# A change to a kernel

A Trainium2 kernel in Tile. Each change is traced through the code before it is run; then its result is given, and at the end why.

## The inputs

From the reference program:

~~~python
kernel_name = 'mk_seq_preln_d1_jaxref_r4_6e9f82'
~~~

The reference program's inputs, by name, type and shape:

~~~text
L0_attn_u: float32 [4, 2048, 256]
L0_attn_W_in: float32 [1024, 256]
L0_attn_b_in: float32 [1024]
L0_attn_W_x: float32 [48, 512]
L0_attn_b_x: float32 [48]
L0_attn_W_dt: float32 [512, 16]
L0_attn_b_dt: float32 [512]
L0_attn_A_log: float32 [512, 16]
L0_attn_D: float32 [512]
L0_attn_W_out: float32 [256, 512]
L0_attn_b_out: float32 [256]
L0_ffn_Wg: float32 [4, 256]
L0_ffn_bg: float32 [4]
L0_ffn_Wi: float32 [1024, 256]
L0_ffn_Wo: float32 [256, 1024]
L0_ffn_A: float32 [4, 4, 256]
L0_ffn_B: float32 [4, 1024, 4]
~~~

## The kernel

This version passes the check below.

~~~python
from contextlib import ExitStack
import concourse.bass as bass
import concourse.tile as tile
from concourse import mybir
from concourse.masks import make_identity
from concourse._compat import with_exitstack
F32 = mybir.dt.float32
AF = mybir.ActivationFunctionType
ALU = mybir.AluOpType
AX = mybir.AxisListType
P = 128
TC = 512
NJ = TC // P
EPS = 1e-5
class InOrder:
    def __init__(self, tc, engine):
        self._tc, self._engine = tc, engine
    def __getattr__(self, name):
        f = getattr(self._engine, name)
        def call(*args, **kwargs):
            return self._tc.keep_in_program_order(f(*args, **kwargs))
        return call
class Step:
    def __init__(self, engine, cost, emit, after=(), takes=0, gives=0, locks=False, unlocks=False):
        self.engine, self.cost, self.emit = engine, cost, emit
        self.after, self.takes, self.gives = list(after), takes, gives
        self.locks, self.unlocks = locks, unlocks
        self.end = None
class Pacer:
    LATENCY = 0.2
    MARGIN = 0.5
    MOST = 0.8
    BEGIN = {"pe": 0.7, "act": 0.3, "pool": 0.5, "sp": 0.0}
    END = {"pe": 2.2, "act": 1.5, "pool": 2.5, "sp": 99.0}
    def __init__(self, banks):
        self.now = dict.fromkeys(("pe", "act", "dve", "pool", "sp"), 0.0)
        self.banks = [0.0] * banks
        self.threads, self.locked, self.quiet = [], False, False
    def add(self, steps, first=False):
        for a, b in zip(steps, steps[1:]):
            if not b.after:
                b.after = [a]
        self.threads.insert(0 if first else len(self.threads), list(steps))
        return steps
    def start(self, x):
        if any(y.end is None for y in x.after) or x.takes > len(self.banks) or (x.locks and self.locked):
            return None
        t = self.now[x.engine]
        for y in x.after:
            t = max(t, y.end + (self.LATENCY if y.engine != x.engine else 0))
        if x.takes:
            t = max(t, sorted(self.banks)[x.takes - 1] + self.LATENCY)
        return t
    def write(self, x):
        t = self.start(x)
        assert t is not None
        x.emit()
        x.end = self.now[x.engine] = t + x.cost
        self.banks = sorted(self.banks)[x.takes :] + [x.end] * x.gives
        self.locked = (self.locked or x.locks) and not x.unlocks
        return x
    def run(self, engine, cost, emit, after=()):
        return self.write(Step(engine, cost, emit, [y for y in after if y is not None]))
    def heads(self, thread):
        seen = {}
        for x in thread:
            seen.setdefault(x.engine, x)
            if len(seen) == len(self.now):
                break
        return list(seen.values())
    def fill(self):
        begin = self.now["dve"]
        again = True
        while again:
            again = False
            for thread in self.threads:
                for x in self.heads(thread):
                    if (x.engine != "dve" or self.fits(x, begin)) and self.ready(x):
                        self.write(x)
                        thread.remove(x)
                        again = True
                        break
                if again:
                    break
        self.threads = [t for t in self.threads if t]
    def fits(self, x, begin):
        v = self.now["dve"]
        return v == begin or v + x.cost <= begin + self.MOST
    def ready(self, x):
        t = self.start(x)
        if t is None:
            return False
        v = self.now["dve"]
        if self.quiet and x.engine == "act" and x.cost > self.MOST:
            return False
        if x.engine == "dve":
            t = max([y.end for y in x.after if y.engine != "dve"], default=0.0)
            return t + self.LATENCY + self.MARGIN <= v
        return t <= v + self.BEGIN[x.engine] and (t + x.cost <= v + self.END[x.engine] or t <= v - 0.5)
    def force(self, last):
        while last.end is None:
            need, todo = set(), [last]
            while todo:
                x = todo.pop()
                if x.end is None and x not in need:
                    need.add(x)
                    todo += x.after
                    for t in self.threads:
                        if x in t:
                            todo += [y for y in t[: t.index(x)] if y.engine == x.engine]
            heads = [(x, t) for t in self.threads for x in self.heads(t) if self.start(x) is not None]
            x, thread = min(
                [h for h in heads if h[0] in need] or heads, key=lambda h: self.start(h[0])
            )
            self.write(x)
            thread.remove(x)
            self.threads = [t for t in self.threads if t]
@with_exitstack
def ssm_moe_layer_kernel(
    ctx: ExitStack,
    tc: tile.TileContext,
    u: bass.AP,
    w_inT: bass.AP,
    b_in: bass.AP,
    w_xT: bass.AP,
    b_x: bass.AP,
    w_dtT: bass.AP,
    b_dt: bass.AP,
    a_log: bass.AP,
    d_skip: bass.AP,
    w_outT: bass.AP,
    b_out: bass.AP,
    wgaT: bass.AP,
    bg: bass.AP,
    wiT: bass.AP,
    woT: bass.AP,
    bmT: bass.AP,
    out: bass.AP,
):
    nc = tc.nc
    B, T, DM = u.shape
    DI2 = w_inT.shape[1]
    DI = DI2 // 2
    R = w_dtT.shape[0]
    NX = w_xT.shape[1]
    N = (NX - R) // 2
    E = bg.shape[1]
    ER = bmT.shape[0]
    LR = ER // E
    F = wiT.shape[1]
    KM = DM // P
    ND = DI // P
    NF = F // P
    TOPK = 2
    NN = 2
    NG = N // NN
    ND2 = 2
    NH = ND // ND2
    CPB = T // TC
    NCHUNK = B * CPB
    BANKS = 3
    const = ctx.enter_context(tc.tile_pool(name="const", bufs=1))
    chunk = ctx.enter_context(tc.tile_pool(name="chunk", bufs=2))
    scanp = ctx.enter_context(tc.tile_pool(name="scanp", bufs=4))
    work = ctx.enter_context(tc.tile_pool(name="work", bufs=2))
    wide = ctx.enter_context(tc.tile_pool(name="wide", bufs=1))
    small = ctx.enter_context(tc.tile_pool(name="small", bufs=2))
    scratch = ctx.enter_context(tc.tile_pool(name="scratch", bufs=3, space=bass.MemoryType.DRAM))
    ps_y = ctx.enter_context(tc.tile_pool(name="ps_y", bufs=1, space=bass.MemoryType.PSUM))
    ps_a = ctx.enter_context(tc.tile_pool(name="ps_a", bufs=3, space=bass.MemoryType.PSUM))
    ps = ctx.enter_context(tc.tile_pool(name="ps", bufs=BANKS, space=bass.MemoryType.PSUM))
    u_flat = u.flatten_outer_dims()
    out_flat = out.flatten_outer_dims()
    def load_u(c, tag):
        t = chunk.tile([P, NJ, DM], F32, tag=tag, name=f"{tag}_{c}", bufs=1 if tag == "ua" else 2)
        nc.sync.dma_start(t, u_flat[c * TC : (c + 1) * TC, :].rearrange("(j p) d -> p j d", p=P))
        return t
    us = {0: load_u(0, "ua")}
    def resident(shape, src, name):
        t = const.tile(shape, F32, tag=name, name=name)
        nc.sync.dma_start(t, src)
        return t
    w_in_sb = const.tile([P, KM, DI2], F32, tag="w_in_sb", name="w_in_sb")
    w_in_k = w_inT.rearrange("(k p) m -> p k m", p=P)
    nc.sync.dma_start(w_in_sb[:, :, :DI], w_in_k[:, :, :DI])
    XROWS = ((0, 0), (R, R), (2 * R, 0), (3 * R, R + N))
    w_x_sb = const.tile([P, ND, NX + R], F32, tag="w_x_sb", name="w_x_sb")
    for dst, src in XROWS:
        nc.sync.dma_start(
            w_x_sb[:, :, dst : dst + R], w_xT.rearrange("(k p) m -> p k m", p=P)[:, :, src : src + R]
        )
    b_x_sb = const.tile([NX + R, 1], F32, tag="b_x_sb", name="b_x_sb")
    w_dt_sb = const.tile([32 * 2, DI], F32, tag="w_dt_sb", name="w_dt_sb")
    for dst, src in XROWS:
        nc.sync.dma_start(b_x_sb[dst : dst + R, :], b_x[src : src + R, :])
    for r in range(2):
        nc.sync.dma_start(w_dt_sb[32 * r : 32 * r + R, :], w_dtT)
    b_in_sb = resident([P, DI2 // P], b_in, "b_in_sb")
    b_dt_sb = resident([P, ND], b_dt, "b_dt_sb")
    a_sb = resident([P, ND, N], a_log, "a_sb")
    d_sb = resident([P, ND], d_skip, "d_sb")
    nc.sync.dma_start(w_in_sb[:, :, DI:], w_in_k[:, :, DI:])
    w_out_sb = resident([P, ND, DM], w_outT.rearrange("(k p) m -> p k m", p=P), "w_out_sb")
    b_out_sb = resident([P, DM], b_out.partition_broadcast(P), "b_out_sb")
    wga_sb = resident([P, KM, E + ER], wgaT.rearrange("(k p) m -> p k m", p=P), "wga_sb")
    bg_sb = resident([P, E], bg.partition_broadcast(P), "bg_sb")
    wi_sb = resident([P, KM, F], wiT.rearrange("(k p) m -> p k m", p=P), "wi_sb")
    wo_sb = resident([P, NF, DM], woT.rearrange("(k p) m -> p k m", p=P), "wo_sb")
    bm_sb = const.tile([32 * TOPK, F], F32, tag="bm_sb", name="bm_sb")
    for s in range(TOPK):
        nc.sync.dma_start(bm_sb[32 * s : 32 * s + ER, :], bmT)
    ident = const.tile([P, P], F32, tag="ident", name="ident")
    make_identity(nc, ident)
    mhalf = const.tile([P, NJ], F32, tag="mhalf", name="mhalf")
    nc.gpsimd.memset(mhalf, -0.5)
    lower = const.tile([P, E, E], F32, tag="lower", name="lower")
    nc.gpsimd.memset(lower, 0.0)
    for i in range(1, E):
        nc.gpsimd.memset(lower[:, i, 0:i], 1.0)
    lowm = const.tile([P, NJ, 32 * TOPK], F32, tag="lowm", name="lowm")
    nc.gpsimd.memset(lowm, 0.0)
    carry = const.tile([P, ND, N], F32, tag="carry", name="carry")
    def mm_tile(name):
        return ps.tile([P, TC], F32, tag="mm", name=name)
    pe, act, dve, pool = (InOrder(tc, e) for e in (nc.tensor, nc.scalar, nc.vector, nc.gpsimd))
    pacer = Pacer(BANKS)
    st = {}
    wc_sb = const.tile([P, KM, NX + R], F32, tag="wc_sb", name="wc_sb")
    bc_sb = const.tile([NX + R, 1], F32, tag="bc_sb", name="bc_sb")
    def join_x():
        w_d = wide.tile([P, ND, KM, P], F32, tag="x2T", name="w_d")
        for m in range(ND):
            pm = mm_tile(f"pw_{m}")
            for k in range(KM):
                pe.transpose(pm[:, k * P : (k + 1) * P], w_in_sb[:, k, m * P : (m + 1) * P], ident)
            dve.tensor_copy(w_d[:, m].rearrange("p k q -> p (k q)"), pm[:, : KM * P])
        pm = mm_tile("pwc")
        for k in range(KM):
            for m in range(ND):
                pe.matmul(
                    pm[:, k * P : k * P + NX + R], lhsT=w_d[:, m, k, :], rhs=w_x_sb[:, m, :],
                    start=(m == 0), stop=(m == ND - 1),
                )
        dve.tensor_copy(wc_sb, pm[:, : KM * P].rearrange("p (k q) -> p k q", k=KM)[:, :, : NX + R])
        pm = mm_tile("pbc")
        for m in range(ND):
            pe.matmul(
                pm[: NX + R, 0:1], lhsT=w_x_sb[:, m, :], rhs=b_in_sb[:, m : m + 1],
                start=(m == 0), stop=(m == ND - 1),
            )
        dve.tensor_tensor(bc_sb, pm[: NX + R, 0:1], b_x_sb, ALU.add)
    def layernorm_T(src, dst, name, then=None):
        q = {}
        def stats(j):
            if j == 0:
                q["mv"] = small.tile([P, NJ, 2], F32, tag=f"mv{name[0]}", name=f"mv_{name}")
            x = small.tile([P, 6], F32, tag="st", name=f"st_{name}_{j}")
            dve.bn_stats(x, src()[:, j, :])
            dve.bn_aggr(q["mv"][:, j, :], x)
        def rstd():
            ve = small.tile([P, NJ], F32, tag="ve", name=f"ve_{name}")
            q["rstd"] = small.tile([P, NJ], F32, tag="rstd", name=f"rstd_{name}")
            q["nmr"] = small.tile([P, NJ], F32, tag="nmr", name=f"nmr_{name}")
            pool.tensor_scalar_add(ve, q["mv"][:, :, 1], EPS)
            pool.tensor_tensor(q["rstd"], ve, mhalf, ALU.pow)
            pool.tensor_tensor(ve, q["mv"][:, :, 0], q["rstd"], ALU.mult)
            pool.tensor_scalar_mul(q["nmr"], ve, -1.0)
        def norm(j):
            q["xn", j] = work.tile([P, DM], F32, tag=f"xn{j}", name=f"xn_{name}_{j}", bufs=1)
            act.activation(
                q["xn", j], src()[:, j, :], AF.Identity,
                scale=q["rstd"][:, j : j + 1], bias=q["nmr"][:, j : j + 1],
            )
        def turn(k):
            q["pt", k] = mm_tile(f"pt_{name}_{k}")
            for j in range(NJ):
                pe.transpose(
                    q["pt", k][:, j * P : (j + 1) * P], q["xn", j][:, k * P : (k + 1) * P], ident
                )
        def out_(k):
            act.copy(dst()[:, k, :], q["pt", k])
        steps = [Step("dve", 0.54, lambda j=j: stats(j)) for j in range(NJ)]
        steps += [Step("pool", 1.75, rstd)]
        steps += [Step("act", 0.5, lambda j=j: norm(j), locks=j == 0) for j in range(NJ)]
        norms = steps[-1]
        turns = [
            Step("pe", 0.45, lambda k=k: turn(k), after=[norms], takes=1, unlocks=k == KM - 1)
            for k in range(KM)
        ]
        outs = [Step("act", 0.5, lambda k=k: out_(k), after=[turns[k]], gives=1) for k in range(KM)]
        if then:
            steps.append(then)
        return steps + turns + outs
    def front_norm(c):
        def load():
            if c + 1 < NCHUNK:
                us[c + 1] = load_u(c + 1, "ua")
        return layernorm_T(lambda: us[c], lambda: st[c]["xnT"], f"a{c}", Step("sp", 5.0, load))
    def front(c, norm, taken=()):
        s = st[c] = {"y": {}}
        q = {}
        s["xnT"] = chunk.tile([P, KM, TC], F32, tag="xnT", name=f"xnT_{c}", bufs=1)
        def p_in(mw):
            pm = q["in", mw] = mm_tile(f"pin_{c}_{mw}")
            for k in range(KM):
                pe.matmul(
                    pm, lhsT=w_in_sb[:, k, mw * P : (mw + 1) * P], rhs=s["xnT"][:, k, :],
                    start=(k == 0), stop=(k == KM - 1),
                )
        def hold(k):
            if k not in s:
                s[k] = chunk.tile([P, ND, TC], F32, tag=k, name=f"{k}_{c}")
            return s[k]
        def a_in(dst, m, mw):
            act.activation(hold(dst)[:, m, :], q["in", mw], AF.Identity, bias=b_in_sb[:, mw : mw + 1])
        def p_dbc():
            pm = q["dbc"] = mm_tile(f"pdbc_{c}")
            for k in range(KM):
                pe.matmul(
                    pm[: NX + R, :], lhsT=wc_sb[:, k, :], rhs=s["xnT"][:, k, :],
                    start=(k == 0), stop=(k == KM - 1),
                )
        def a_dbc():
            s["dbc"] = work.tile([NX + R, TC], F32, tag="dbc", name=f"dbc_{c}", bufs=1)
            act.activation(s["dbc"], q["dbc"][: NX + R, :], AF.Identity, bias=bc_sb)
            s["bc"] = scratch.tile([2 * N, TC], F32, tag="bc", name=f"bc_{c}")
            for h in range(2):
                nc.sync.dma_start(
                    s["bc"][h * N : (h + 1) * N, :], s["dbc"][32 * h + R : 32 * h + R + N, :]
                )
        def p_dt(m):
            for i in range(2):
                r = slice(32 * i, 32 * i + R)
                pm = q["dt", m + i] = mm_tile(f"pdt_{c}_{m + i}")
                pe.matmul(
                    pm, lhsT=w_dt_sb[r, (m + i) * P : (m + i + 1) * P], rhs=s["dbc"][r, :],
                    start=True, stop=True,
                )
        def a_dt(m):
            act.activation(
                hold("delta")[:, m, :], q["dt", m], AF.Identity, bias=b_dt_sb[:, m : m + 1]
            )
        s["soft"] = Step("act", 0.0, None)
        def softplus():
            s["soft"].end = pacer.now["act"]
            act.activation(s["delta"], s["delta"], AF.Softplus)
        def xdt(m):
            pool.tensor_tensor(hold("xdt")[:, m, :], s["delta"][:, m, :], s["xT"][:, m, :], ALU.mult)
        def silu():
            act.activation(s["g"], s["g"], AF.Silu)
        steps = list(norm)
        ln = steps[-1]
        for x in steps[-2 * KM :]:
            x.after += taken
        steps.append(Step("pe", 1.75, p_dbc, after=[ln], takes=1))
        steps.append(Step("act", 0.57, a_dbc, gives=1))
        dbc = steps[-1]
        dts, ins = [], []
        for m in range(0, ND, 2):
            dts.append(Step("pe", 1.1, lambda m=m: p_dt(m), after=[dbc], takes=2))
            for i in range(2):
                dts.append(Step("act", 0.57, lambda m=m + i: a_dt(m), after=[dts[-1]], gives=1))
        soft = Step("act", 4.5, softplus, after=[dts[-1]])
        for m in range(ND):
            ins.append(Step("pe", 1.75, lambda m=m: p_in(m), after=[ln], takes=1))
            ins.append(Step("act", 0.57, lambda m=m: a_in("xT", m, m), after=[ins[-1]], gives=1))
        steps += dts + [soft] + ins if c == 0 else ins + dts + [soft]
        xdts = [
            Step("pool", 1.27, lambda m=m: xdt(m), after=[soft, ins[2 * m + 1]]) for m in range(ND)
        ]
        steps += xdts
        gate = []
        for m in range(ND):
            gate.append(Step("pe", 1.75, lambda m=m: p_in(ND + m), after=[ln], takes=1))
            gate.append(Step("act", 0.57, lambda m=m: a_in("g", m, ND + m), gives=1))
        gate.append(Step("act", 4.4, silu))
        return steps, gate, dbc, xdts
    def open_y(c, d):
        s = st[c]
        q = {}
        def scale():
            q["xd"] = work.tile([P, TC], F32, tag="xd", name=f"xd_{c}_{d}", bufs=1)
            act.activation(q["xd"], s["xT"][:, d, :], AF.Copy, scale=d_sb[:, d : d + 1])
        def turn():
            y = s["y"][d] = ps_y.tile([P, NJ, P], F32, tag=f"y{d % ND2}", name=f"y{d}_{c}")
            for j in range(NJ):
                pe.matmul(
                    y[:, j, :], lhsT=q["xd"][:, j * P : (j + 1) * P], rhs=ident, is_transpose=True,
                    start=(j == 0), stop=False, skip_group_check=True,
                )
        return scale, turn
    def close_y(c, d):
        s = st[c]
        q = {}
        def copy():
            q["yt"] = work.tile([P, NJ, P], F32, tag="yt", name=f"yt_{c}_{d}")
            act.copy(q["yt"], s["y"][d])
        def turn():
            q["pm"] = mm_tile(f"py_{c}_{d}")
            for j in range(NJ):
                pe.transpose(q["pm"][:, j * P : (j + 1) * P], q["yt"][:, j, :], ident)
        def gate():
            dve.tensor_tensor(s["g"][:, d, :], s["g"][:, d, :], q["pm"], ALU.mult)
        return copy, Step("pe", 0.45, turn, takes=1), Step("dve", 0.6, gate, gives=1)
    def tail(c):
        s = st[c]
        q = {}
        def p_out(h, j):
            if j == 0:
                q["po", h] = mm_tile(f"po_{c}_{h}")
            for k in range(ND):
                t = (2 * h + j) * P
                pe.matmul(
                    q["po", h][:, j * DM : (j + 1) * DM], lhsT=s["g"][:, k, t : t + P], rhs=w_out_sb[:, k, :],
                    start=(k == 0), stop=(k == ND - 1),
                )
        def add(h):
            uh = s["u"][:, 2 * h : 2 * h + 2, :].rearrange("p j d -> p (j d)")
            dve.tensor_tensor(uh, uh, q["po", h], ALU.add)
        def load():
            s["u"] = load_u(c, "u")
        def add_b():
            pool.tensor_tensor(s["u"], s["u"], b_out_sb[:, None, :].to_broadcast([P, NJ, DM]), ALU.add)
        steps = [Step("sp", 5.0, load), Step("pool", 2.36, add_b)]
        bias = steps[-1]
        for h in range(NJ // 2):
            steps.append(Step("pe", 1.75, lambda h=h: p_out(h, 0), takes=1))
            steps.append(Step("pe", 1.75, lambda h=h: p_out(h, 1)))
            steps.append(Step("dve", 0.6, lambda h=h: add(h), gives=1))
            steps[-1].after = [steps[-2], bias]
        return steps
    def ffn(c):
        s = st[c]
        q = {}
        s["x2T"] = wide.tile([P, KM, TC], F32, tag="x2T", name=f"x2T_{c}")
        def p_route():
            pm = q["lg"] = mm_tile(f"plg_{c}")
            plg = q["plg"] = pm[:, : NJ * (E + ER)].rearrange("p (j e) -> p j e", j=NJ)
            for j in range(NJ):
                for k in range(KM):
                    pe.matmul(
                        plg[:, j, :], lhsT=s["x2T"][:, k, j * P : (j + 1) * P], rhs=wga_sb[:, k, :],
                        start=(k == 0), stop=(k == KM - 1),
                    )
        def low_():
            q["low"] = small.tile([P, NJ, E, LR], F32, tag="low", name=f"low_{c}")
            act.copy(q["low"].rearrange("p j e r -> p j (e r)"), q["plg"][:, :, E : E + ER])
        def room(n):
            o = NJ * (E + ER) + n * NJ * E
            return q["lg"][:, o : o + NJ * E].rearrange("p (j e) -> p j e", j=NJ)
        def logits():
            dve.tensor_tensor(
                room(0), q["plg"][:, :, 0:E], bg_sb[:, None, :].to_broadcast([P, NJ, E]), ALU.add
            )
            q["red"] = small.tile([P, NJ], F32, tag="red", name=f"red_{c}")
            dve.tensor_reduce(q["red"], room(0), AX.X, ALU.max, negate=True)
        def exp_():
            for j in range(NJ):
                act.activation(room(1)[:, j, :], room(0)[:, j, :], AF.Exp, bias=q["red"][:, j : j + 1])
        def softmax():
            sm = small.tile([P, NJ], F32, tag="sm", name=f"sm_{c}")
            dve.tensor_reduce(sm, room(1), AX.X, ALU.add)
            dve.reciprocal(sm, sm)
            p_ = q["p"] = small.tile([P, NJ, E], F32, tag="p_", name=f"p_{c}")
            dve.tensor_tensor(p_, room(1), sm[:, :, None].to_broadcast([P, NJ, E]), ALU.mult)
            dve.tensor_copy(room(2), p_)
            o = NJ * (E + ER) + 3 * NJ * E
            eq = q["lg"][:, o : o + NJ * E * E].rearrange("p (j e i) -> p j e i", j=NJ, e=E)
            gt = small.tile([P, NJ, E, E], F32, tag="gt", name=f"gt_{c}", bufs=1)
            p_j = room(2)[:, :, None, :].to_broadcast([P, NJ, E, E])
            p_i = p_[:, :, :, None].to_broadcast([P, NJ, E, E])
            dve.tensor_tensor(eq, p_j, p_i, ALU.is_equal)
            dve.tensor_tensor(gt, p_j, p_i, ALU.is_gt)
            dve.tensor_tensor(eq, eq, lower[:, None, :, :].to_broadcast([P, NJ, E, E]), ALU.mult)
            dve.tensor_tensor(eq, eq, gt, ALU.add)
            dve.tensor_reduce(room(1), eq, AX.X, ALU.add)
            m = q["m"] = small.tile([P, TOPK, NJ, E], F32, tag="m", name=f"m_{c}")
            for k in range(TOPK):
                dve.tensor_scalar(m[:, k], room(1), float(k), None, ALU.is_equal)
        def fold(x, shape, name):
            n = E
            while n > 1:
                n //= 2
                y = small.tile([*shape, n], F32, tag=f"{name}{n}", name=f"{name}{n}_{c}")
                lead = (slice(None),) * len(shape)
                pool.tensor_tensor(y, x[(*lead, slice(0, n))], x[(*lead, slice(n, 2 * n))], ALU.add)
                x = y
            return x
        def top():
            m = q["m"]
            mp = small.tile([P, TOPK, NJ, E], F32, tag="mp", name=f"mp_{c}")
            pool.tensor_tensor(mp, m, q["p"][:, None, :, :].to_broadcast([P, TOPK, NJ, E]), ALU.mult)
            s["topv"] = fold(mp, (P, TOPK, NJ), "topv").rearrange("p k j o -> p k (j o)")
            pool.tensor_tensor(m[:, 0], m[:, 0], m[:, 1], ALU.subtract)
        def ratio():
            q["rho"] = small.tile([P, NJ], F32, tag="rho", name=f"rho_{c}")
            dve.reciprocal(q["rho"], s["topv"][:, 0, :])
        def mask():
            for k in range(TOPK):
                pool.tensor_tensor(
                    lowm[:, :, 32 * k : 32 * k + ER].rearrange("p j (e r) -> p j e r", e=E),
                    q["low"],
                    q["m"][:, k, :, :, None].to_broadcast([P, NJ, E, LR]),
                    ALU.mult,
                )
            pool.tensor_tensor(q["rho"], q["rho"], s["topv"][:, 1, :], ALU.mult)
        def p_turn():
            pl = q["pl"] = mm_tile(f"plT_{c}")
            for j in range(NJ):
                pe.transpose(pl[: 32 * TOPK, j * P : (j + 1) * P], lowm[:, j, :], ident)
            pr = q["pr"] = mm_tile(f"prho_{c}")
            for j in range(NJ):
                pe.matmul(
                    pr[:, j * P : (j + 1) * P], lhsT=q["rho"][:, j : j + 1].to_broadcast([P, P]), rhs=ident,
                    start=True, stop=True,
                )
        def a_turn():
            s["lowT"] = small.tile([32 * TOPK, TC], F32, tag="lowT", name=f"lowT_{c}", bufs=1)
            act.copy(s["lowT"], q["pl"][: 32 * TOPK, :])
            s["rho"] = wide.tile([P, TC], F32, tag="rhob", name=f"rhob_{c}")
            act.copy(s["rho"], q["pr"])
            s["hT"] = wide.tile([P, NF, TC], F32, tag="hT", name=f"hT_{c}")
        def p_base(f):
            pm = q["z", f] = mm_tile(f"pz_{c}_{f}")
            for k in range(KM):
                pe.matmul(
                    pm, lhsT=wi_sb[:, k, f * P : (f + 1) * P], rhs=s["x2T"][:, k, :], start=(k == 0),
                    stop=False, skip_group_check=True,
                )
        def p_low(f):
            for k, x in ((1, f), (0, f - 1)):
                if 0 <= x < NF:
                    r = slice(32 * k, 32 * k + ER)
                    pe.matmul(
                        q["z", x], lhsT=bm_sb[r, x * P : (x + 1) * P], rhs=s["lowT"][r, :], start=False,
                        stop=True, skip_group_check=True,
                    )
        def v_z1(f):
            z1 = q["z1", f] = work.tile([P, TC], F32, tag="z1", name=f"z1_{c}_{f}")
            dve.scalar_tensor_tensor(z1, q["z", f], 0.0, s["rho"], ALU.max, ALU.mult)
        def v_h(f):
            dve.scalar_tensor_tensor(s["hT"][:, f, :], q["z", f], 0.0, q["z1", f], ALU.max, ALU.add)
        def p_down(h, j, half):
            if j == 0 and half == 0:
                q["pf", h] = mm_tile(f"pf_{c}_{h}")
            t = (2 * h + j) * P
            for f in range(half * (NF // 2), (half + 1) * (NF // 2)):
                pe.matmul(
                    q["pf", h][:, j * DM : (j + 1) * DM], lhsT=s["hT"][:, f, t : t + P], rhs=wo_sb[:, f, :],
                    start=(f == 0), stop=(f == NF - 1),
                )
        def add(h, j):
            uj = s["u"][:, 2 * h + j, :]
            dve.scalar_tensor_tensor(
                uj, q["pf", h][:, j * DM : (j + 1) * DM], s["topv"][:, 0, 2 * h + j : 2 * h + j + 1], uj,
                ALU.mult, ALU.add,
            )
        def store():
            nc.sync.dma_start(out_flat[c * TC : (c + 1) * TC, :].rearrange("(j p) d -> p j d", p=P), s["u"])
            del st[c]
        steps = layernorm_T(lambda: s["u"], lambda: s["x2T"], f"f{c}")
        steps += [
            Step("pe", 2.0, p_route, takes=1),
            Step("act", 0.21, low_),
            Step("dve", 0.34, logits),
            Step("act", 0.85, exp_),
            Step("dve", 1.9, softmax, gives=1),
            Step("pool", 1.0, top),
            Step("dve", 0.17, ratio),
            Step("pool", 0.8, mask),
            Step("pe", 2.1, p_turn, takes=2),
            Step("act", 1.15, a_turn, gives=2),
        ]
        last = steps[-1]
        z1s, hs = [], []
        steps.append(Step("pe", 1.75, lambda: p_base(0), after=[last], takes=1))
        for f in range(NF + 1):
            after = [steps[-1], *z1s[f - 1 :]]
            low = Step("pe", 1.06 if 0 < f < NF else 0.9, lambda f=f: p_low(f), after=after)
            steps.append(low)
            if f < NF:
                z1s.append(Step("dve", 0.6, lambda f=f: v_z1(f), after=[low]))
                steps.append(z1s[f])
            if f:
                hs.append(Step("dve", 0.6, lambda f=f: v_h(f - 1), after=[low], gives=1))
                steps.append(hs[f - 1])
            if f + 1 < NF:
                steps.append(Step("pe", 1.75, lambda f=f + 1: p_base(f), after=[last], takes=1))
        for h in range(NJ // 2):
            downs = []
            for j in range(2):
                for half in range(2):
                    downs.append(
                        Step(
                            "pe", 1.75, lambda h=h, j=j, half=half: p_down(h, j, half), after=[hs[-1]],
                            takes=1 if j == half == 0 else 0,
                        )
                    )
            steps += downs
            for j in range(2):
                steps.append(Step("dve", 0.39, lambda h=h, j=j: add(h, j), after=[downs[-1]], gives=j))
        steps.append(Step("sp", 3.0, store))
        return steps
    bcs = {}
    def load_bc(i, h):
        if i >= NCHUNK * NH * NG:
            return
        c, g = i // (NH * NG), i % NG
        t = scanp.tile([P, NN, TC], F32, tag="BC"[h], name=f"{'BC'[h]}_{i}", bufs=3)
        src = st[c]["bc"][h * N + g * NN : h * N + (g + 1) * NN, :]
        nc.sync.dma_start(t, src.partition_broadcast(P))
        bcs[i, h] = t
    states = [
        (c, (c * NH + hf) * NG + g, hf * ND2 + dd, g * NN + k)
        for c in range(NCHUNK) for hf in range(NH) for g in range(NG) for dd in range(ND2) for k in range(NN)
    ]
    PER = len(states) // NCHUNK
    AHEAD_A, AHEAD_B = 2, 4
    dAs, dBxs, hCs = {}, {}, {}
    def decay(i):
        c, _, d, n = states[i]
        dAs[i] = ps_a.tile([P, TC], F32, tag="dA", name=f"dA_{i}")
        act.activation(dAs[i], st[c]["delta"][:, d, :], AF.Exp, scale=a_sb[:, d, n : n + 1])
    def enter(i):
        c, ib, d, n = states[i]
        if n % NN:
            return
        t = scanp.tile([P, NN, TC], F32, tag="dBx", name=f"dBx_{i}", bufs=3)
        pool.tensor_tensor(
            t, st[c]["xdt"][:, d : d + 1, :].to_broadcast([P, NN, TC]), bcs[ib, 0], ALU.mult
        )
        for k in range(NN):
            dBxs[i + k] = t[:, k, :]
    def scan(i):
        c, ib, d, n = states[i]
        init = 0.0 if c % CPB == 0 else carry[:, d, n : n + 1]
        out_ = dAs[i]
        if shared(i):
            out_ = hCs[i] = scanp.tile([P, TC], F32, tag="hS", name=f"hS_{i}", bufs=2)
        dve.tensor_tensor_scan(out_, dAs[i], dBxs.pop(i), init, ALU.mult, ALU.add)
        dAs[i] = out_
    def shared(i):
        c, ib, d, n = states[i]
        return n % NN == 0 and d % ND2 == 0
    def read(i):
        c, ib, d, n = states[i]
        if shared(i):
            pool.tensor_tensor(hCs[i], hCs[i], bcs[ib, 1][:, n % NN, :], ALU.mult)
            return
        hCs[i] = scanp.tile([P, TC], F32, tag="hC", name=f"hC_{i}", bufs=3)
        dve.tensor_tensor(hCs[i], dAs.pop(i), bcs[ib, 1][:, n % NN, :], ALU.mult)
    def keep(i):
        c, _, d, n = states[i]
        if (c + 1) % CPB:
            act.copy(carry[:, d, n : n + 1], dAs[i][:, TC - 1 : TC])
    def sum_y(i):
        c, _, d, n = states[i]
        h = hCs.pop(i)
        for j in range(NJ):
            pe.matmul(
                st[c]["y"][d][:, j, :], lhsT=h[:, j * P : (j + 1) * P], rhs=ident, is_transpose=True,
                start=False, stop=(n == N - 1), skip_group_check=True,
            )
    def group(i):
        at = i % (NN * ND2)
        if at == 0:
            load_bc(i // (NN * ND2) + 3, 0)
        if at == 1:
            load_bc(i // (NN * ND2) + 2, 1)
    M = len(states)
    A, X, S, C, Y = ([None] * (M + 8) for _ in range(5))
    last_out = before_last = None
    deadline, silus, gates, norms = {}, {}, {}, {}
    def begin(c):
        nonlocal last_out, before_last, loaded, g
        gate_after = []
        if c:
            outp = tail(c - 1)
            if before_last:
                outp[0].after = [before_last]
            outp[2].after = gates[c - 1]
            gate_after = [outp[-2]]
            steps = ffn(c - 1)
            steps[0].after = [outp[-1]] + ([last_out] if last_out else [])
            last_out, before_last = steps[-1], last_out
            pacer.add(outp)
        if c + 1 < NCHUNK:
            norm = norms.pop(c + 1, None) or front_norm(c + 1)
            f, g, *deadline[c + 1] = front(c + 1, norm[NJ if c else 0 :], [g[-3]])
            g[0].after += gate_after
            silus[c + 1] = g[-1]
            if not c:
                f[0].after = [loaded]
            loaded = next(x for x in f if x.engine == "sp")
            if c + 2 < NCHUNK:
                norms[c + 2] = front_norm(c + 2)
                stats = norms[c + 2][:NJ]
                stats[0].after = [loaded, st[c + 1]["soft"]]
                norms[c + 2][NJ].after = [stats[-1]]
                pacer.add(stats, first=True)
            pacer.add(f)
            pacer.add(g)
        if c:
            pacer.add(steps)
    spare = small.tile([P, 1], F32, tag="spare", name="spare", bufs=1)
    act.activation(spare, mhalf[:, 0:1], AF.Softplus)
    f, g, dbc, xdts = front(0, front_norm(0))
    pacer.add(f)
    pacer.force(f[2 * NJ])
    join_x()
    pacer.force(dbc)
    silus[0] = g[-1]
    loaded = next(x for x in f if x.engine == "sp")
    for i in range(3):
        load_bc(i, 0)
    for i in range(2):
        load_bc(i, 1)
    pacer.force(xdts[0])
    act.activation(a_sb, a_sb, AF.Exp)
    dve.tensor_scalar_mul(a_sb, a_sb, -1.0)
    pacer.add(g)
    for i in range(0, AHEAD_B, NN):
        pacer.force(xdts[states[i][2]])
        X[i] = X[i + 1] = pacer.run("pool", 2.32, lambda: enter(i))
    for i in range(AHEAD_A + 1):
        A[i] = pacer.run("act", 0.63, lambda: decay(i))
    for d in range(ND2):
        scale, turn = open_y(0, d)
        xd = pacer.run("act", 0.63, scale)
        pacer.run("pe", 0.5, turn, [xd])
    begin(0)
    xds, turn, summed = {}, None, []
    for i in range(M + 4):
        pacer.quiet = (i + 5) % (PER // NH) < 8
        if turn:
            pacer.run("pe", 0.5, *turn)
            turn = None
        if 1 <= i <= M:
            pacer.run("act", 0.15, lambda: keep(i - 1), [S[i - 1]])
        for e in (1, 4):
            if i + e < M + 3 and i + e >= 3:
                c, _, d, n = states[i + e - 3]
                c2, d2 = (c + 1, d - ND2) if d >= ND2 else (c, d + ND2)
                if n == N - 1 and e == (1 if d % ND2 else 4) and c2 < NCHUNK:
                    scale, x = open_y(c2, d2)
                    xds[c2, d2] = x, [pacer.run("act", 0.63, scale)]
        if 3 <= i < M + 3:
            c, _, d, n = states[i - 3]
            if n == N - 1:
                copy, *steps = close_y(c, d)
                steps[0].after = [pacer.run("act", 0.5, copy, [Y[i - 3]]), silus[c]]
                pacer.add(steps, first=True)
                gates.setdefault(c, []).append(steps[-1])
                turn = xds.pop((c + 1, d - ND2) if d >= ND2 else (c, d + ND2), None)
                if d == ND - 1:
                    begin(c + 1)
        if i < M:
            at = i % PER
            if i == PER // NH - AHEAD_B - 1:
                pacer.force(xdts[-1])
            if states[i][0] + 1 in deadline:
                dbc, xdts = deadline[states[i][0] + 1]
                if at == PER - 3 * NN * ND2 - 2:
                    pacer.force(dbc)
                if at == PER - AHEAD_B - 6:
                    pacer.force(xdts[0].after[0])
                if at == PER - AHEAD_B - 1:
                    pacer.force(xdts[-1])
            S[i] = pacer.run("dve", 1.2 if states[i][0] % CPB else 1.14, lambda: scan(i), [A[i], X[i]])
        if i + AHEAD_B < M and i % NN == 0:
            X[i + AHEAD_B] = X[i + AHEAD_B + 1] = pacer.run(
                "pool", 2.32, lambda: enter(i + AHEAD_B), [S[i - 1]]
            )
        pacer.fill()
        if 1 <= i <= M:
            if shared(i - 1):
                C[i - 1] = pacer.run("pool", 1.23, lambda: read(i - 1), [S[i - 1]])
            else:
                C[i - 1] = pacer.run("dve", 0.6, lambda: read(i - 1), [S[i - 1], *summed[-3:-2]])
            if i + AHEAD_A < M:
                A[i + AHEAD_A] = pacer.run(
                    "act", 0.63, lambda: decay(i + AHEAD_A), [(S if shared(i - 1) else C)[i - 1]]
                )
        for late in (3, 2):
            if late <= i < M + late and (late == 3) == shared(i - late):
                Y[i - late] = pacer.run("pe", 0.5, lambda: sum_y(i - late), [C[i - late]])
                if late == 2:
                    summed.append(Y[i - late])
        if i < M:
            group(i)
        pacer.fill()
    pacer.force(last_out)
def kernel(**inputs):
    import numpy as np
    import concourse.bacc as bacc
    from concourse.bass_utils import run_bass_kernel_spmd
    x = {k: np.asarray(v) for k, v in inputs.items()}
    a = {k[len("L0_attn_"):]: v for k, v in x.items() if k.startswith("L0_attn_")}
    f = {k[len("L0_ffn_"):]: v for k, v in x.items() if k.startswith("L0_ffn_")}
    def by_partition(v):
        return np.moveaxis(v.reshape(-1, P, *v.shape[1:]), 0, 1)
    n_er = f["A"].shape[0] * f["A"].shape[1]
    laid_out = {
        "u": a["u"],
        "w_inT": a["W_in"].T,
        "b_in": by_partition(a["b_in"]),
        "w_xT": a["W_x"].T,
        "b_x": a["b_x"][:, None],
        "w_dtT": a["W_dt"].T,
        "b_dt": by_partition(a["b_dt"]),
        "a_log": by_partition(a["A_log"]),
        "d_skip": by_partition(a["D"]),
        "w_outT": a["W_out"].T,
        "b_out": a["b_out"][None, :],
        "wgaT": np.concatenate([f["Wg"], f["A"].reshape(n_er, -1)], axis=0).T,
        "bg": f["bg"][None, :],
        "wiT": f["Wi"].T,
        "woT": f["Wo"].T,
        "bmT": f["B"].transpose(0, 2, 1).reshape(n_er, -1),
    }
    nc = bacc.Bacc("TRN2", target_bir_lowering=False, num_devices=1)
    arrays, args = {}, []
    for name, v in laid_out.items():
        v = np.ascontiguousarray(v)
        arrays[f"in_{name}_dram"] = v
        args.append(
            nc.dram_tensor(f"in_{name}_dram", v.shape, mybir.dt.from_np(v.dtype), kind="ExternalInput").ap()
        )
    args.append(nc.dram_tensor("out_dram", a["u"].shape, F32, kind="ExternalOutput").ap())
    with tile.TileContext(nc) as tc:
        ssm_moe_layer_kernel(tc, *args)
    r = run_bass_kernel_spmd(nc, [arrays], core_ids=[0])
    return r.results[0]["out_dram"]
~~~

## The check

Each version is built for the chip and then run in the instruction-level simulator with its race detector on. The run must end, and the outputs must be finite and agree with the reference within bounds. A version can fail by a data race, a semaphore race, a deadlock, NaN or inf, wrong values, a read of memory that it has not written, or a refusal by the build. The simulator fills memory that was never written with NaN and refuses most reads of bytes that still belong to an earlier tile. Tile gives a tile its slot at its first write; tiles of one tag take their slots in the order in which the code first writes them, while other ready work may be reordered; a deadlock over slots is found when the kernel is built. The race detector takes semaphore waits and drains, with what follows from them, as order. Queue order serves between TensorE's matmuls and transposes, except in the row-tile case below; on another engine it does not order a compute instruction's write after an earlier compute instruction's read, whatever the distance. It also counts as data races, when nothing orders them, two engines on one PSUM bank and 32-partition quadrant, reads included; two matmuls from different row tiles of one tiling mode into one bank and quadrant; and two Pool instructions in which different Q7 cores both read or both write the same 16 partitions, the cores being counted from each operand's start partition. A wait on an engine's compute instruction covers its earlier compute instructions. Most reads of SBUF or PSUM bytes last written under another tensor's name are refused, padding included.

## Change 1, to the kernel above

~~~diff
--- before.py
+++ after.py
@@ -30,17 +30,23 @@
     LATENCY = 0.2
     MARGIN = 0.5
     MOST = 0.8
-    BEGIN = {"pe": 0.7, "act": 0.3, "pool": 0.5, "sp": 0.0}
+    BEGIN = {"pe": 0.7, "act": 0.6, "pool": 0.5, "sp": 0.0}
     END = {"pe": 2.2, "act": 1.5, "pool": 2.5, "sp": 99.0}
     def __init__(self, banks):
         self.now = dict.fromkeys(("pe", "act", "dve", "pool", "sp"), 0.0)
         self.banks = [0.0] * banks
+        self.of = {}
         self.threads, self.locked, self.quiet = [], False, False
-    def add(self, steps, first=False):
+    def add(self, steps, first=False, of=""):
         for a, b in zip(steps, steps[1:]):
             if not b.after:
                 b.after = [a]
-        self.threads.insert(0 if first else len(self.threads), list(steps))
+        at = 0 if first else len(self.threads)
+        while not first and of == "front" and at and self.of.get(id(self.threads[at - 1])) == "inner":
+            at -= 1
+        steps = list(steps)
+        self.of[id(steps)] = of
+        self.threads.insert(at, steps)
         return steps
     def start(self, x):
         if any(y.end is None for y in x.after) or x.takes > len(self.banks) or (x.locks and self.locked):
@@ -492,9 +498,6 @@
             pool.tensor_tensor(mp, m, q["p"][:, None, :, :].to_broadcast([P, TOPK, NJ, E]), ALU.mult)
             s["topv"] = fold(mp, (P, TOPK, NJ), "topv").rearrange("p k j o -> p k (j o)")
             pool.tensor_tensor(m[:, 0], m[:, 0], m[:, 1], ALU.subtract)
-        def ratio():
-            q["rho"] = small.tile([P, NJ], F32, tag="rho", name=f"rho_{c}")
-            dve.reciprocal(q["rho"], s["topv"][:, 0, :])
         def mask():
             for k in range(TOPK):
                 pool.tensor_tensor(
@@ -503,62 +506,68 @@
                     q["m"][:, k, :, :, None].to_broadcast([P, NJ, E, LR]),
                     ALU.mult,
                 )
-            pool.tensor_tensor(q["rho"], q["rho"], s["topv"][:, 1, :], ALU.mult)
         def p_turn():
             pl = q["pl"] = mm_tile(f"plT_{c}")
             for j in range(NJ):
                 pe.transpose(pl[: 32 * TOPK, j * P : (j + 1) * P], lowm[:, j, :], ident)
-            pr = q["pr"] = mm_tile(f"prho_{c}")
-            for j in range(NJ):
-                pe.matmul(
-                    pr[:, j * P : (j + 1) * P], lhsT=q["rho"][:, j : j + 1].to_broadcast([P, P]), rhs=ident,
-                    start=True, stop=True,
-                )
         def a_turn():
             s["lowT"] = small.tile([32 * TOPK, TC], F32, tag="lowT", name=f"lowT_{c}", bufs=1)
             act.copy(s["lowT"], q["pl"][: 32 * TOPK, :])
-            s["rho"] = wide.tile([P, TC], F32, tag="rhob", name=f"rhob_{c}")
-            act.copy(s["rho"], q["pr"])
-            s["hT"] = wide.tile([P, NF, TC], F32, tag="hT", name=f"hT_{c}")
-        def p_base(f):
-            pm = q["z", f] = mm_tile(f"pz_{c}_{f}")
-            for k in range(KM):
+        HF = F // 2
+        NK = 2 * NJ
+        def p_base(k):
+            j, half = divmod(k, 2)
+            pm = q["z", k] = mm_tile(f"pz_{c}_{k}")
+            for m in range(KM):
                 pe.matmul(
-                    pm, lhsT=wi_sb[:, k, f * P : (f + 1) * P], rhs=s["x2T"][:, k, :], start=(k == 0),
-                    stop=False, skip_group_check=True,
-                )
-        def p_low(f):
-            for k, x in ((1, f), (0, f - 1)):
-                if 0 <= x < NF:
-                    r = slice(32 * k, 32 * k + ER)
+                    pm, lhsT=s["x2T"][:, m, j * P : (j + 1) * P], rhs=wi_sb[:, m, half * HF : (half + 1) * HF],
+                    start=(m == 0), stop=False, skip_group_check=True,
+                )
+        def p_low(k):
+            for slot, x in ((1, k), (0, k - 1)):
+                if 0 <= x < NK:
+                    j, half = divmod(x, 2)
+                    r = slice(32 * slot, 32 * slot + ER)
                     pe.matmul(
-                        q["z", x], lhsT=bm_sb[r, x * P : (x + 1) * P], rhs=s["lowT"][r, :], start=False,
-                        stop=True, skip_group_check=True,
+                        q["z", x], lhsT=s["lowT"][r, j * P : (j + 1) * P],
+                        rhs=bm_sb[r, half * HF : (half + 1) * HF], start=False, stop=True,
+                        skip_group_check=True,
                     )
-        def v_z1(f):
-            z1 = q["z1", f] = work.tile([P, TC], F32, tag="z1", name=f"z1_{c}_{f}")
-            dve.scalar_tensor_tensor(z1, q["z", f], 0.0, s["rho"], ALU.max, ALU.mult)
-        def v_h(f):
-            dve.scalar_tensor_tensor(s["hT"][:, f, :], q["z", f], 0.0, q["z1", f], ALU.max, ALU.add)
-        def p_down(h, j, half):
-            if j == 0 and half == 0:
-                q["pf", h] = mm_tile(f"pf_{c}_{h}")
-            t = (2 * h + j) * P
+        def a_relu(k, slot):
+            h = q["h", k, slot] = work.tile([P, HF], F32, tag=f"h{slot}", name=f"h{slot}_{c}_{k}")
+            act.activation(h, q["z", k], AF.Relu, scale=s["topv"][:, slot, k // 2 : k // 2 + 1])
+        def p_hT(k):
+            pm = q["hT", k] = mm_tile(f"phT_{c}_{k}")
+            for slot in (1, 0):
+                for b in range(HF // P):
+                    pe.matmul(
+                        pm[:, b * P : (b + 1) * P], lhsT=q["h", k, slot][:, b * P : (b + 1) * P], rhs=ident,
+                        is_transpose=True, start=(slot == 1 and b == 0), stop=(slot == 0),
+                        skip_group_check=True,
+                    )
+        def a_hT(k):
+            j, half = divmod(k, 2)
+            if half == 0:
+                q["h", j] = wide.tile([P, NF, P], F32, tag="hT", name=f"hT_{c}_{j}", bufs=2)
+            act.copy(
+                q["h", j][:, half * (NF // 2) : (half + 1) * (NF // 2), :],
+                q["hT", k].rearrange("p (f t) -> p f t", t=P),
+            )
+        def p_down(j, half):
+            if not half:
+                q["f", j] = mm_tile(f"pf_{c}_{j}")
             for f in range(half * (NF // 2), (half + 1) * (NF // 2)):
                 pe.matmul(
-                    q["pf", h][:, j * DM : (j + 1) * DM], lhsT=s["hT"][:, f, t : t + P], rhs=wo_sb[:, f, :],
-                    start=(f == 0), stop=(f == NF - 1),
-                )
-        def add(h, j):
-            uj = s["u"][:, 2 * h + j, :]
-            dve.scalar_tensor_tensor(
-                uj, q["pf", h][:, j * DM : (j + 1) * DM], s["topv"][:, 0, 2 * h + j : 2 * h + j + 1], uj,
-                ALU.mult, ALU.add,
-            )
+                    q["f", j][:, :DM], lhsT=q["h", j][:, f, :], rhs=wo_sb[:, f, :], start=(f == 0), stop=(f == NF - 1)
+                )
+        def add(j):
+            dve.tensor_tensor(s["u"][:, j, :], q["f", j][:, :DM], s["u"][:, j, :], ALU.add)
         def store():
             nc.sync.dma_start(out_flat[c * TC : (c + 1) * TC, :].rearrange("(j p) d -> p j d", p=P), s["u"])
             del st[c]
         steps = layernorm_T(lambda: s["u"], lambda: s["x2T"], f"f{c}")
+        for x in steps[-2 * KM :]:
+            x.after += held.get("x2T", [])
         steps += [
             Step("pe", 2.0, p_route, takes=1),
             Step("act", 0.21, low_),
@@ -566,42 +575,43 @@
             Step("act", 0.85, exp_),
             Step("dve", 1.9, softmax, gives=1),
             Step("pool", 1.0, top),
-            Step("dve", 0.17, ratio),
-            Step("pool", 0.8, mask),
-            Step("pe", 2.1, p_turn, takes=2),
-            Step("act", 1.15, a_turn, gives=2),
+            Step("pool", 0.6, mask),
+            Step("pe", 0.5, p_turn, takes=1),
+            Step("act", 0.5, a_turn, gives=1),
         ]
         last = steps[-1]
-        z1s, hs = [], []
-        steps.append(Step("pe", 1.75, lambda: p_base(0), after=[last], takes=1))
-        for f in range(NF + 1):
-            after = [steps[-1], *z1s[f - 1 :]]
-            low = Step("pe", 1.06 if 0 < f < NF else 0.9, lambda f=f: p_low(f), after=after)
+        for x in steps[-3:]:
+            x.after = [steps[steps.index(x) - 1]] + held.get("low", [])
+        z1s, hs, copies = [], [], []
+        bases = [Step("pe", 1.75, lambda k=k: p_base(k), after=[last], takes=1) for k in range(NK)]
+        steps.append(bases[0])
+        for k in range(NK + 1):
+            low = Step(
+                "pe", 1.06 if 0 < k < NK else 0.9, lambda k=k: p_low(k), after=bases[k : k + 1] + z1s[-1:]
+            )
             steps.append(low)
-            if f < NF:
-                z1s.append(Step("dve", 0.6, lambda f=f: v_z1(f), after=[low]))
-                steps.append(z1s[f])
-            if f:
-                hs.append(Step("dve", 0.6, lambda f=f: v_h(f - 1), after=[low], gives=1))
-                steps.append(hs[f - 1])
-            if f + 1 < NF:
-                steps.append(Step("pe", 1.75, lambda f=f + 1: p_base(f), after=[last], takes=1))
-        for h in range(NJ // 2):
-            downs = []
-            for j in range(2):
-                for half in range(2):
-                    downs.append(
-                        Step(
-                            "pe", 1.75, lambda h=h, j=j, half=half: p_down(h, j, half), after=[hs[-1]],
-                            takes=1 if j == half == 0 else 0,
+            if k:
+                hs.append(Step("act", 0.57, lambda k=k: a_relu(k - 1, 0), after=[low], gives=1))
+                steps.append(hs[-1])
+            if k < NK:
+                z1s.append(Step("act", 0.57, lambda k=k: a_relu(k, 1), after=[low]))
+                steps.append(z1s[-1])
+            steps += bases[k + 1 : k + 2]
+            if k:
+                steps.append(Step("pe", 0.9, lambda k=k: p_hT(k - 1), after=[hs[-1]], takes=1))
+                steps.append(Step("act", 0.5, lambda k=k: a_hT(k - 1), after=[steps[-1]], gives=1))
+                copies.append(steps[-1])
+            for j in range(NJ):
+                if k == min(2 * j + 3, NK):
+                    for h in range(2):
+                        steps.append(
+                            Step("pe", 1.75, lambda j=j, h=h: p_down(j, h), after=[copies[2 * j + 1]], takes=1 - h)
                         )
-                    )
-            steps += downs
-            for j in range(2):
-                steps.append(Step("dve", 0.39, lambda h=h, j=j: add(h, j), after=[downs[-1]], gives=j))
+                    steps.append(Step("dve", 0.33, lambda j=j: add(j), after=[steps[-1]], gives=1))
+        held["x2T"], held["low"] = [bases[-1]], [low]
         steps.append(Step("sp", 3.0, store))
         return steps
-    bcs = {}
+    bcs, held = {}, {}
     def load_bc(i, h):
         if i >= NCHUNK * NH * NG:
             return
@@ -615,11 +625,14 @@
         for c in range(NCHUNK) for hf in range(NH) for g in range(NG) for dd in range(ND2) for k in range(NN)
     ]
     PER = len(states) // NCHUNK
-    AHEAD_A, AHEAD_B = 2, 4
+    AHEAD_A, AHEAD_B = 3, 4
     dAs, dBxs, hCs = {}, {}, {}
     def decay(i):
         c, _, d, n = states[i]
-        dAs[i] = ps_a.tile([P, TC], F32, tag="dA", name=f"dA_{i}")
+        if shared(i):
+            dAs[i] = scanp.tile([P, TC], F32, tag="hS", name=f"hS_{i}", bufs=3)
+        else:
+            dAs[i] = ps_a.tile([P, TC], F32, tag="dA", name=f"dA_{i}")
         act.activation(dAs[i], st[c]["delta"][:, d, :], AF.Exp, scale=a_sb[:, d, n : n + 1])
     def enter(i):
         c, ib, d, n = states[i]
@@ -634,20 +647,17 @@
     def scan(i):
         c, ib, d, n = states[i]
         init = 0.0 if c % CPB == 0 else carry[:, d, n : n + 1]
-        out_ = dAs[i]
-        if shared(i):
-            out_ = hCs[i] = scanp.tile([P, TC], F32, tag="hS", name=f"hS_{i}", bufs=2)
-        dve.tensor_tensor_scan(out_, dAs[i], dBxs.pop(i), init, ALU.mult, ALU.add)
-        dAs[i] = out_
+        dve.tensor_tensor_scan(dAs[i], dAs[i], dBxs.pop(i), init, ALU.mult, ALU.add)
     def shared(i):
         c, ib, d, n = states[i]
         return n % NN == 0 and d % ND2 == 0
     def read(i):
         c, ib, d, n = states[i]
         if shared(i):
+            hCs[i] = dAs.pop(i)
             pool.tensor_tensor(hCs[i], hCs[i], bcs[ib, 1][:, n % NN, :], ALU.mult)
             return
-        hCs[i] = scanp.tile([P, TC], F32, tag="hC", name=f"hC_{i}", bufs=3)
+        hCs[i] = scanp.tile([P, TC], F32, tag="hC", name=f"hC_{i}", bufs=5)
         dve.tensor_tensor(hCs[i], dAs.pop(i), bcs[ib, 1][:, n % NN, :], ALU.mult)
     def keep(i):
         c, _, d, n = states[i]
@@ -678,12 +688,12 @@
             outp = tail(c - 1)
             if before_last:
                 outp[0].after = [before_last]
-            outp[2].after = gates[c - 1]
+            outp[2].after = gates[c - 1] + outp[1:2]
             gate_after = [outp[-2]]
             steps = ffn(c - 1)
-            steps[0].after = [outp[-1]] + ([last_out] if last_out else [])
+            steps[0].after = [outp[-1]]
             last_out, before_last = steps[-1], last_out
-            pacer.add(outp)
+            pacer.add(outp, of="front")
         if c + 1 < NCHUNK:
             norm = norms.pop(c + 1, None) or front_norm(c + 1)
             f, g, *deadline[c + 1] = front(c + 1, norm[NJ if c else 0 :], [g[-3]])
@@ -698,10 +708,10 @@
                 stats[0].after = [loaded, st[c + 1]["soft"]]
                 norms[c + 2][NJ].after = [stats[-1]]
                 pacer.add(stats, first=True)
-            pacer.add(f)
-            pacer.add(g)
+            pacer.add(f, of="front")
+            pacer.add(g, of="gate")
         if c:
-            pacer.add(steps)
+            pacer.add(steps, of="inner")
     spare = small.tile([P, 1], F32, tag="spare", name="spare", bufs=1)
     act.activation(spare, mhalf[:, 0:1], AF.Softplus)
     f, g, dbc, xdts = front(0, front_norm(0))
@@ -776,11 +786,11 @@
             if shared(i - 1):
                 C[i - 1] = pacer.run("pool", 1.23, lambda: read(i - 1), [S[i - 1]])
             else:
-                C[i - 1] = pacer.run("dve", 0.6, lambda: read(i - 1), [S[i - 1], *summed[-3:-2]])
+                C[i - 1] = pacer.run("dve", 0.6, lambda: read(i - 1), [S[i - 1], *summed[-5:-4]])
             if i + AHEAD_A < M:
-                A[i + AHEAD_A] = pacer.run(
-                    "act", 0.63, lambda: decay(i + AHEAD_A), [(S if shared(i - 1) else C)[i - 1]]
-                )
+                x = i + AHEAD_A
+                old = Y[x - 12] if shared(x) else C[[y for y in range(x) if not shared(y)][-3]]
+                A[x] = pacer.run("act", 0.63, lambda: decay(x), [old])
         for late in (3, 2):
             if late <= i < M + late and (late == 3) == shared(i - late):
                 Y[i - late] = pacer.run("pe", 0.5, lambda: sum_y(i - late), [C[i - late]])
~~~

### Trace

1. Hunks in order.
 - `Pacer`: `BEGIN["act"]` goes from 0.3 to 0.6; `add` gains labels and inserts "front" threads ahead of trailing "inner" ones.
 - `ffn`: `ratio`, `rho`, `rhob` and `z1` go. z is now [tokens, HF], with tags `h0`/`h1` (`work`, 2 buffers each) and `hT` as [P, NF, P] with 2 buffers. Two Relu activations and accumulating transposes replace the DVE pair, and `p_down`/`add` work per j.
 - Step list: rebuilt, with `held["x2T"]` and `held["low"]`.
 - Scan: `AHEAD_A` 3; shared decays go to SBUF tag `hS` (3 buffers); the scan is in place; `hC` has 5 buffers.
 - `begin`: `outp[2].after` gains the bias, `steps[0].after` loses `last_out`, and threads are labelled.
 - Loop: `summed[-5:-4]` and new `old` dependencies for decays.

2. Shapes. `32 * h + R` against `XROWS` gives R = N = 16. Two DM halves fit one mm tile, so DM = 256 and KM = 2. A half `p_down` is priced 1.75, like two 512-column matmuls, so NF // 2 = 4, F = 1024, HF = 512. The printed `pm` [P, 512] matches `wi_sb[:, m, half * HF : ...]`, and `"p (f t) -> p f t"` gives 4 blocks for NF // 2 = 4. By the same pricing ND = 4, so PER = 64.

3. Space per partition. `hT` 16384 → 8192, `z1` −4096, `rhob` −2048, `h0`/`h1` +8192, `hS` +2048, `hC` +4096. The sum is 0 bytes, and small `rho` also goes. PSUM stays at ps_y 2 + ps_a 3 + ps 3 = 8 banks.

4. Arithmetic. The old code formed topv0·(relu(z0) + relu(z1)·topv1/topv0). The new `scale=s["topv"][:, slot, k // 2 : k // 2 + 1]` gives relu(topv·z), equal because softmax weights are positive. Tokens are now the partitions of z, and topv is [P, 2, NJ] by token, so the pointer is per token. `p_down` yields tokens × DM in `[:, :DM]`, and `add` has no further weight. Equal up to rounding.

5. Does `p_hT` accumulate correctly? Only (slot 1, b 0) has start. By the Trainium skill's PSUM page that clears the whole bank's bits and not the data. Blocks 1 to 3 of slot 1 therefore overwrite, and slot 0 adds where bits are set. The page says the never-accumulating transposes are those of 1- or 2-byte elements; these are fp32, which set bits. Each block gets h1ᵀ + h0ᵀ.

6. Row tiles in `p_low(k)`. Slot 1 (rows 32..) writes z_k and slot 0 (rows 0..) writes z_{k-1}, in separate banks. The same z gets slot 0 only in `p_low(k+1)`, whose `z1s[-1:]` is relu(k, 1). That Act read waits for the slot 1 matmul and the slot 0 write waits for the read, so two row tiles never meet in one bank.

7. Trips of the ffn loop. k=0: low(0), relu(0,1), base(1). k=1: low(1), relu(0,0), relu(1,1), base(2), hT(0), copy(0). k=3: `min(3, 8)` emits p_down(0), and `copies[1]` exists. k=8: low has `[]` plus z1s[-1]; relu(7,0), hT(7), copy(7), p_down(3) after `copies[7]`. p_down(2) came at 7. Banks: z_k, z_{k+1} and hT make at most 3, and `gives=1` on relu(·,0), on the copy and on `add` returns each. Every take follows an emitted give, so mm slots cannot cycle.

8. Slots of h and hT. h1 of k reuses that of k−2, read by hT(k−2), which precedes low(k) in the thread's PE order. hT of j=2 (copy(4), trip 5) reuses j=0, read by p_down(0) in trip 3. Closed by thread order.

9. Two ffns at once. Are single buffers overwritten? x2T turns and copies carry `held["x2T"]`, the previous last base. mask, p_turn and a_turn carry `held["low"]`, the previous last low, guarding lowT. `outp[0].after = [before_last]` makes tail(c−1) wait for store(c−3), so at most two ffns overlap, matching two-buffer topv, p_, m and u. `xn` is guarded by `locks`. A later ffn could hold the lock while waiting for x2T, yet an earlier ffn past its own norm needs no lock, and `force` falls back on any startable head.

10. Shared decay. i % 4 == 0 is shared. x reuses the slot of x−12, and `Y[x - 12]` was emitted in trip x−9, against trip x−3 for the decay. For x = 4 and 8 the index is −8 and −4, entries beyond M that stay None and are filtered. `keep(i - 1)` reads dAs before `read` pops it and multiplies in place; Tile orders Act read before Pool write.

11. Unshared decay. The third previous unshared state is x−4: 5→1, 6→2, 7→3, 9→5. `C[x - 4]` is emitted in trip x−3, just above the decay. The prefill 0..3 takes one hS and three dA slots. Decay of a new chunk comes at in-chunk position 61, while softplus is forced at 54. hC has five slots and reads emitted long before.

12. Operands. Relu reads PSUM with an SBUF pointer scale and writes SBUF. `add` has one PSUM input. The shared scan has both inputs in SBUF from partition 0, in place element for element. Pool sees only SBUF. Every live list in `self.of` was registered by `add`, so a reused id is overwritten.

13. With `last_out` dropped from `steps[0].after`, what forces store(NCHUNK−2)? The end is `pacer.force(last_out)` for the last ffn only. Through `held` that needs low(8) of the earlier one, not its last hT, p_down or store. The last chunk's fills must therefore finish it. It is added at trip 2 of the last chunk, with 64 trips of about 1.85 µs, about 118 µs. Tail about 15, norm and routing about 20, eight k trips at about 5.5 µs of PE beside 0.5 µs of sum per trip, about 60: roughly 95 to 100. No front competes there. A backlog from the chunk before could eat the margin, because PE in a middle chunk is loaded to about 109 of 118 µs. The estimate fits, but no line guarantees it; an unstored chunk would leave NaN in the output.

14. Weighing. Arithmetic, slots, banks and ordering close by steps 4 to 12. The one open risk is step 13, which depends on pacing and by estimate clears. The riskiest new access is the shared decay's hS reuse, closed by `Y[x - 12]` in `old`. The forecast is a pass, with unwritten output rows as the likeliest failure.

Verdict before the run: it passes the check (chance of passing: 73 in 100).

### Result

The version produced NaN or inf.

~~~text
output 0 (4, 2048, 256): relative error nan (under 2e-2 is asked for); farthest at (3, 1024, 0): nan for -0.04825890064239502; 131072 of 2097152 elements are not finite
~~~

## Trying a fix

Step 13 names this fault. The 131072 non-finite elements are 512 × 256, one chunk, and (3, 1024, 0) starts chunk 3 · 4 + 2 = 14, which is NCHUNK-2. Its store was never emitted, so the end must force `before_last` as well as `last_out`.

~~~diff
--- before.py
+++ after.py
@@ -800,4 +800,5 @@
             group(i)
         pacer.fill()
+    pacer.force(before_last)
     pacer.force(last_out)
 def kernel(**inputs):
~~~

After `begin(NCHUNK)`, `before_last` is the store of chunk 14 and `last_out` that of chunk 15, so both are emitted. Chunk 13's store is already required by the load of `tail(15)`. No tile or byte is added. The risk is a bank shortage or a race among newly emitted steps; after `p_low(8)` the older chunk needs only one bank at a time and returns each, so a pass is likely. Chance of passing: 92 in 100.

The patched version deadlocked.

~~~text
DeadlockException: Deadlock detected!
Tile u_15_19244 (needed by I-19245, InstDMACopy from kernel.py::182) is waiting for a slot of tag 'u' of pool 'chunk' (bufs=2); all of that tag's slots are held by u_13_17378, u_14_18406.
Tile h1_14_1_19025 (needed by I-19026, InstActivation from kernel.py::21) is waiting for a slot of tag 'h1' of pool 'work' (bufs=2); all of that tag's slots are held by h1_13_7_18932, h1_14_0_19015.
Tile phT_14_0_19032 (needed by I-19033, InstMatmult from kernel.py::21) is waiting for a slot of tag 'mm' of pool 'ps' (bufs=3); all of that tag's slots are held by pz_13_7_18909, pz_14_1_19018, pz_14_2_19027.
If the tiles on a line above must be live at the same time, raise bufs= for their tag or give some of them another tag.
  line 841, in kernel: with tile.TileContext(nc) as tc:
~~~

### A second try, on top of the first

The first cause stands, but its patch fell short: it forced store 14 before store 13. `force` prefers steps the target needs. Chunk 14 needs, through `held`, only `p_low(8)` of chunk 13, so that chunk's later steps were left behind. Activation I-19026 of `h1_14_1` waits for the slot of `h1_14_0`, freed by `p_hT(0)` of chunk 14, or for that of `h1_13_7`, freed by `p_hT(7)` of chunk 13. That transpose also needs `a_relu(7, 0)`, likely the instruction between `pz_14_2_19027` and `phT_14_0_19032`, hence behind I-19026 in ScalarE's pinned order. The relu would also free `pz_13_7_18909`, so tag `mm` is stuck too, and `u_13_17378` stays until its store, which blocks `u_15_19244`. A repair must drain every ffn oldest first. Doing so at the end leaves the earlier program, which built once, unchanged.

~~~diff
--- before.py
+++ after.py
@@ -611,4 +611,5 @@
         held["x2T"], held["low"] = [bases[-1]], [low]
         steps.append(Step("sp", 3.0, store))
+        held.setdefault("stores", []).append(steps[-1])
         return steps
     bcs, held = {}, {}
@@ -800,6 +801,6 @@
             group(i)
         pacer.fill()
-    pacer.force(before_last)
-    pacer.force(last_out)
+    for x in held["stores"]:
+        pacer.force(x)
 def kernel(**inputs):
     import numpy as np
~~~

`force` returns at once for stores already emitted. Store 13 then completes from its own thread: the relu gives the bank that `p_hT(7)` takes, and the copy gives the one that `p_down` takes. Stores 14 and 15 follow in order, so no later ffn should claim an `h1` or `mm` slot first. No tile is added. The remaining risk is the fallback on other heads while banks are short, or an ordering fault the deadlock hid. Chance of passing: 85 in 100.

The patched version passed the check.

The run bears out draining the stores oldest first; the patched version was not run on a chip. The patch puts every store into the program and keeps the second fault out of the final drain. "A repair must drain every ffn oldest first" is false: a `held` entry naming the last `p_hT` would guard `h1` too. Inside the loop that gap, and the one for `hT` with `p_down(3)`, remains for `fill` and `force` to avoid by pacing.

## Why change 1 failed

A step added to a thread and then neither filled nor forced is not in the program; the rule comes from the code. `force` writes what its target needs, and another startable head only when no needed step can start; it stops once the target is written. Before the change `[last_out]` in `steps[0].after` kept each ffn from starting before the previous store, so the last `force` reached them all. That same entry also protected the slots.

The second fault has its own rule. A tile's slot must be freed by steps that do not stand behind its first write in an engine's pinned order. The first write of `h1` at k=1 needs the previous ffn's `p_hT(7)`, which needs that ffn's `a_relu(7, 0)`, or its own ffn's `p_hT(0)`, which here needed the bank that the same relu frees. `held` names neither of the previous ffn's two steps, so a `force` aimed at the newer ffn may emit its relu first, and ScalarE then waits for itself.

A chip is harmed by the first fault too, since no instruction writes those rows.

The trace in hindsight. Step 13 found the hole and named the symptom, then discounted it: "The estimate fits, but no line guarantees it". It summed throughput, about 95 to 100 against 118 µs. `ready` does not admit work by throughput: a DVE step must have its inputs from other engines `LATENCY + MARGIN` before `now["dve"]`, PE and Act steps must be able to start within `BEGIN` of it and to end within `END`, the latter waived when they could have started 0.5 or more before it, and each `low` after the first waits for the previous slot 1 relu.

"No front competes there" is true, but ffn(13) competed, and the trace has it only as "A backlog from the chunk before". The deadlock of the first try shows that ffn(13) was itself unfinished when the final forcing began. Taking the missing guarantee as the verdict would have forecast the first failure.

Step 14 rightly named step 13 as the one open risk seen and unwritten output rows as the likeliest failure, and still forecast a pass. Its claim that slots close by steps 4 to 12 is too wide: step 8 covers `h1` and `hT` inside one ffn only. The next ffn's h1 of k=1 needs the slot of h1 of k=7 or that of its own k=0, and its hT of j=1 that of j=3; hT(7) and p_down(3) read h1 of k=7 and hT of j=3 after the last low, and no `held` entry names these reads. Step 7's "mm slots cannot cycle" is too wide for the same reason: an emitted give can stand behind a write that waits for another tag, as the relu of `pz_13_7_18909` stood behind I-19026 while `phT_14_0_19032` waited for its bank. The first try met the `h1` half of that gap; no run showed the `hT` half. The byte sum in step 3 and the indices in step 10 recount correctly.

To carry over. When a change drops a dependency in a kernel whose queued steps are emitted only by `fill` or `force`, check that every final store is still reached from a forced step, and that whatever the dependency ordered across chunks, slots included, still has an order; a time estimate for the opportunistic fill is no substitute.
